# A change to a kernel

A Trainium2 kernel in Tile. Each change is traced through the code before it is run; then its result is given, and at the end why.

## The inputs

From the reference program:

~~~python
kernel_name = 'mk_sandwich_d1_jaxref_r8_52352d'
_drawn_inputs = setup_inputs
def setup_inputs(seed: int=0):
    np.random.seed(seed)
    _w = jnp.asarray
    def _L0_attn_setup():
        import jax, jax.numpy as jnp
        import numpy as np
        import math
        B, T, E = (2, 256, 256)
        G, QPG, D = (4, 4, 128)
        def sinusoidal_pe(t, d, dtype):
            pos = jnp.arange(t, dtype=jnp.float32)[:, None]
            i = jnp.arange(0, d, 2, dtype=jnp.float32)
            inv_freq = jnp.exp(-(jnp.log(10000.0) * i / d))
            ang = pos * inv_freq
            pe = jnp.zeros((t, d), dtype=jnp.float32)
            pe = pe.at[:, 0::2].set(jnp.sin(ang)).at[:, 1::2].set(jnp.cos(ang))
            return pe.astype(dtype)
        key = jax.random.key(seed)
        ks = jax.random.split(key, 6)
        s = lambda fan_in: 1.0 / math.sqrt(fan_in)
        return {'x': jax.random.normal(ks[0], (B, T, E), dtype=jnp.float32), 'wq': jax.random.uniform(ks[1], (E, G * QPG * D), jnp.float32, -s(E), s(E)), 'bq': jax.random.uniform(ks[2], (G * QPG * D,), jnp.float32, -s(E), s(E)), 'wkv': jax.random.uniform(ks[3], (E, 2 * G * D), jnp.float32, -s(E), s(E)), 'bkv': jax.random.uniform(ks[4], (2 * G * D,), jnp.float32, -s(E), s(E)), 'wo': jax.random.uniform(ks[5], (G * QPG * D, E), jnp.float32, -s(G * QPG * D), s(G * QPG * D))}
    _L0_attn_in = _L0_attn_setup()
    def _L0_ffn_setup():
        import jax, jax.numpy as jnp
        import numpy as np
        H = 256
        F = 176
        E = 64
        TOP_K = 6
        CAP = 64
        SCALE = 1.0
        F_SH = 2 * F
        B, S = (1, 256)
        key = jax.random.key(seed)
        ks = jax.random.split(key, 8)
        s = 0.02
        return {'hidden_states': jax.random.normal(ks[0], (B, S, H), jnp.float32), 'gate_w': jax.random.normal(ks[1], (E, H), jnp.float32) * s, 'w_gate': jax.random.normal(ks[2], (E, H, F), jnp.float32) * s, 'w_up': jax.random.normal(ks[3], (E, H, F), jnp.float32) * s, 'w_down': jax.random.normal(ks[4], (E, F, H), jnp.float32) * s, 'sh_gate': jax.random.normal(ks[5], (F_SH, H), jnp.float32) * s, 'sh_up': jax.random.normal(ks[6], (F_SH, H), jnp.float32) * s, 'sh_down': jax.random.normal(ks[7], (H, F_SH), jnp.float32) * s}
    _L0_ffn_in = _L0_ffn_setup()
    _d = {'L0_attn_x': _L0_attn_in['x'], 'L0_attn_wq': _L0_attn_in['wq'], 'L0_attn_bq': _L0_attn_in['bq'], 'L0_attn_wkv': _L0_attn_in['wkv'], 'L0_attn_bkv': _L0_attn_in['bkv'], 'L0_attn_wo': _L0_attn_in['wo'], 'L0_ffn_gate_w': _L0_ffn_in['gate_w'], 'L0_ffn_w_gate': _L0_ffn_in['w_gate'], 'L0_ffn_w_up': _L0_ffn_in['w_up'], 'L0_ffn_w_down': _L0_ffn_in['w_down'], 'L0_ffn_sh_gate': _L0_ffn_in['sh_gate'], 'L0_ffn_sh_up': _L0_ffn_in['sh_up'], 'L0_ffn_sh_down': _L0_ffn_in['sh_down']}
    _x0 = _d['L0_attn_x']
    _d['L0_attn_x'] = jax.random.normal(jax.random.fold_in(jax.random.key(seed), 1), (8, 512, 256), dtype=_x0.dtype)
    del _x0
    return _d
def setup_inputs(seed=0):
    import zlib
    import numpy as np
    out = dict(_drawn_inputs(seed))
    spreads = {}
    factors = {'L0_attn_bq': 2.822,
     'L0_ffn_gate_w': 3.506,
     'L0_ffn_w_gate': 2.861,
     'L0_ffn_w_up': 2.748,
     'L0_ffn_w_down': 2.758}
    for name, (base, spread) in spreads.items():
        noise = np.random.default_rng([zlib.crc32(name.encode()), seed]).standard_normal(out[name].shape)
        drawn = base * np.exp(spread * noise) if base else spread * noise
        out[name] = jnp.asarray(drawn.astype(out[name].dtype))
    for name, factor in factors.items():
        out[name] = (out[name] * factor).astype(out[name].dtype)
    return out
~~~

## The kernel

This version passes the check below. Parts that the changes do not touch are left out, as marked.

~~~python
import itertools
import math
from contextlib import ExitStack
import concourse.bass as bass
import concourse.tile as tile
from concourse import mybir
from concourse._compat import with_exitstack
from concourse.bass import ds, ts
from concourse.masks import make_identity
F32 = mybir.dt.float32
U32 = mybir.dt.uint32
I32 = mybir.dt.int32
BF16 = mybir.dt.bfloat16
AF = mybir.ActivationFunctionType
ALU = mybir.AluOpType
AX = mybir.AxisListType
P = 128
B, T, E = 8, 512, 256
NT = B * T
NI = T // P
BS = 32
AT = [0, 4, 7, 9]
NB = AT[-1] + 1
NC = E // P
G, QPG, D = 4, 4, 128
NH = G * QPG
NX, F, TOPK, CAP = 64, 176, 6, 64
FC = F // 2
NM = NX // 2
FSH = 2 * F
SH_CHUNKS = [(0, 128), (128, 128), (256, 96)]
EPS = 1e-5
NEG = -3.0e38
BIG = 3.0e38
ROW = E + NX
EARLY = 5
ET_ROWS = EARLY * T
LROW = ROW + NX
@with_exitstack
def sandwich_kernel(ctx, tc, x, wq, bq_t, wkv, bk_t, bv, wo, gate_wt, w_gate, w_up, w_down,
                    sh_gate_t, sh_up_t, sh_down_t, pe_t, out):
    nc = tc.nc
    PSUM = bass.MemoryType.PSUM
    const = ctx.enter_context(tc.tile_pool(name="const", bufs=1))
    dram = ctx.enter_context(tc.tile_pool(name="dram", bufs=1, space=bass.MemoryType.DRAM))
    small = ctx.enter_context(tc.tile_pool(name="small", bufs=4))
    ps_s = ctx.enter_context(tc.tile_pool(name="ps_s", bufs=3, space=PSUM))
    ps_m = ctx.enter_context(tc.tile_pool(name="ps_m", bufs=3, space=PSUM))
    ps_o = ctx.enter_context(tc.tile_pool(name="ps_o", bufs=1, space=PSUM))
    ex_d = [dram.tile([P, NI, NB * BS], F32, tag=f"ex{n}_d", name=f"ex{n}_d") for n in range(2)]
    x1_d = dram.tile([NT, E], F32, tag="x1_d", name="x1_d")
    xg_d = dram.tile([ET_ROWS + 1, ROW], F32, tag="xg_d", name="xg_d")
    y_d = dram.tile([2 * (ET_ROWS + CAP), E], F32, tag="y_d", name="y_d")
    lxg_d = dram.tile([NT - ET_ROWS, LROW], F32, tag="lxg_d", name="lxg_d")
    ly_d = dram.tile([NT - ET_ROWS, E], F32, tag="ly_d", name="ly_d")
    ident = const.tile([P, P], F32, tag="ident", name="ident")
    make_identity(nc, ident)
    mhalf = const.tile([P, NI], F32, tag="mhalf", name="mhalf")
    nc.gpsimd.memset(mhalf, -0.5)
    def norm_scales(tiles, name):
        n = len(tiles)
        st = small.tile([P, n, 6], F32, tag="st", name=f"st_{name}")
        for i in range(n):
            nc.vector.bn_stats(st[:, i, :], tiles[i])
        return scales_of(st, n, name)
    def scales_of(st, n, name):
        mv = small.tile([P, n, 2], F32, tag="mv", name=f"mv_{name}")
        for i in range(n):
            nc.vector.bn_aggr(mv[:, i, :], st[:, i, :])
        ve = small.tile([P, n], F32, tag="ve", name=f"ve_{name}")
        nc.vector.tensor_scalar_add(ve, mv[:, :, 1], EPS)
        rs = small.tile([P, n], F32, tag="rs", name=f"rs_{name}")
        nc.gpsimd.tensor_tensor(rs, ve, mhalf[:, :n], ALU.pow)
        return mv, rs
    def shifts(mv, rs, name):
        shift = small.tile([P, NI], F32, tag="shift", name=f"shift_{name}")
        nc.vector.scalar_tensor_tensor(shift, mv[:, :, 0], -1.0, rs, ALU.mult, ALU.mult)
        return shift
    def scale_on_act(dst, src, rs, shift, i):
        nc.scalar.activation(dst, src, AF.Identity, bias=shift[:, i : i + 1], scale=rs[:, i : i + 1])
    def tiles_of(t):
        return [t[:, i, :] for i in range(NI)]
    def rows_of(d, first):
        return d[first : first + T, :].rearrange("(i p) e -> p i e", p=P)
    def normalize(dst, src, mv, rs, i):
        nc.vector.tensor_scalar(dst, src, mv[:, i, 0:1], rs[:, i : i + 1], ALU.subtract, ALU.mult)
    def on_act(dst, src):
        nc.scalar.copy(dst, src)
    def on_dve(dst, src):
        nc.vector.tensor_copy(dst, src)
    def transpose_rows(dst, rows, name):
        for c in range(NC):
            pt = ps_s.tile([P, T], F32, tag="s", name=f"pt_{name}_{c}")
            for i in range(NI):
                nc.tensor.transpose(pt[:, ts(i, P)], rows[:, i, ts(c, P)], ident)
            (on_act, on_dve)[c](dst[:, c, :], pt)
    with ExitStack() as part:
        def pool(name, bufs):
            return part.enter_context(tc.tile_pool(name=name, bufs=bufs))
# ... lines 100 to 103 left out
        ET = mybir.EngineType
        order = ExitStack()
        order.enter_context(tc.manual_schedule(engines={ET.PE, ET.DVE, ET.Activation, ET.Pool, ET.SP}))
        def load(ap, shape, name):
            t = wpool.tile(shape, F32, tag=name, name=name)
            nc.sync.dma_start(out=t, in_=ap)
            return t
        def load_x(b):
            t = p2.tile([P, NI, E], F32, tag="x", name=f"x_{b}")
            nc.sync.dma_start(out=t, in_=x[ts(b, T), :].rearrange("(i p) e -> p i e", p=P))
            return t
        x_first = load_x(0)
        wkv_sb = load(wkv.rearrange("(c p) (g k d) -> p c g k d", p=P, g=G, k=2), [P, NC, G, 2, D], "wkv_sb")
        bk_sb = load(bk_t, [D, G], "bk_sb")
        bq_sb = load(bq_t, [D, NH], "bq_sb")
        pe_sb = load(pe_t, [D, T], "pe_sb")
        bv_sb = load(bv.partition_broadcast(P), [P, G * D], "bv_sb")
        wq_sb = load(wq.rearrange("(c p) n -> p c n", p=P), [P, NC, NH * D], "wq_sb")
        wo_sb = load(wo.rearrange("(h d) e -> d h e", d=D), [D, NH, E], "wo_sb")
        sg_sb, su_sb = [wpool.tile([P, NC, FSH + NX // 2], F32, tag=name, name=name) for name in ("sg_sb", "su_sb")]
        for half, (t, w) in enumerate(((sg_sb, sh_gate_t), (su_sb, sh_up_t))):
            nc.sync.dma_start(out=t[:, :, :FSH], in_=w.rearrange("(c p) n -> p c n", p=P))
            nc.sync.dma_start(out=t[:, :, FSH:],
                              in_=gate_wt.rearrange("(c p) n -> p c n", p=P)[:, :, ts(half, NX // 2)])
        sd_sb = wpool.tile([P, len(SH_CHUNKS), E], F32, tag="sd_sb", name="sd_sb")
        for n, (f0, fw) in enumerate(SH_CHUNKS):
            nc.sync.dma_start(out=sd_sb[:fw, n, :], in_=sh_down_t[ds(f0, fw), :])
        mask = wpool.tile([P, T], F32, tag="mask", name="mask")
        nc.gpsimd.memset(mask, 0.0)
        nc.gpsimd.affine_select(out=mask, in_=mask, pattern=[[-1, T]], compare_op=ALU.is_ge,
                                fill=NEG, base=T - P, channel_multiplier=1)
        identb = wpool.tile([P, P], BF16, tag="identb", name="identb")
        nc.vector.tensor_copy(identb, ident)
        keyrow = wpool.tile([P, T // 2], F32, tag="keyrow", name="keyrow")
        for half in range(2):
            nc.gpsimd.iota(keyrow[ts(half, NX), :], pattern=[[-1, T // 2]], base=NT - half * (T // 2),
                           channel_multiplier=0, allow_small_or_imprecise_dtypes=True)
        offs = wpool.tile([P, 1], F32, tag="offs", name="offs")
        own = wpool.tile([P, 1], F32, tag="own", name="own")
        for odd in range(2):
            nc.gpsimd.memset(offs[ts(odd, CAP), :], float(NT + odd * (ET_ROWS + CAP)))
            nc.gpsimd.iota(own[ts(odd, CAP), :], pattern=[[0, 1]], base=0, channel_multiplier=1,
                           allow_small_or_imprecise_dtypes=True)
        ones = wpool.tile([P, P], BF16, tag="ones", name="ones")
        nc.gpsimd.memset(ones, 1.0)
        upto = wpool.tile([P, P], BF16, tag="upto", name="upto")
# ... lines 150 to 152 left out
        places = wpool.tile([P, CAP], F32, tag="places", name="places")
        nc.gpsimd.iota(places, pattern=[[1, CAP]], base=1, channel_multiplier=0,
                       allow_small_or_imprecise_dtypes=True)
        turn = wpool.tile([1, NM], F32, tag="turn", name="turn")
        nc.gpsimd.iota(turn, pattern=[[-1, NM]], base=NM, channel_multiplier=0,
                       allow_small_or_imprecise_dtypes=True)
        def zeros():
            zero = p1.tile([P, ROW], F32, tag="hid", name="zero")
            nc.gpsimd.memset(zero, 0.0)
            nc.sync.dma_start(out=xg_d[ET_ROWS : ET_ROWS + 1, :], in_=zero[0:1, :])
            nc.sync.dma_start(out=y_d[ET_ROWS : ET_ROWS + CAP, :], in_=zero[:CAP, :E])
            yield
            for r in range(ET_ROWS + CAP, 2 * (ET_ROWS + CAP), P):
                n = min(P, 2 * (ET_ROWS + CAP) - r)
                nc.sync.dma_start(out=y_d[r : r + n, :], in_=zero[:n, :E])
                yield
        NK = B * NH
        seqs = {}
        live = {}
        po = {}
        def prepare(b):
            s = seqs[b] = {"kt": []}
            def rows():
                s["x"] = load_x(b) if b else x_first
            def scales():
                s["scales"] = norm_scales(tiles_of(s["x"]), f"a{b}")
            def normal():
                mv, rs = s.pop("scales")
                s["xn"] = p1.tile([P, NI, E], F32, tag="xn", name=f"xn_{b}")
                for i in range(NI):
                    normalize(s["xn"][:, i, :], s["x"][:, i, :], mv, rs, i)
            def turn():
                s["xnt"] = p2.tile([P, NC, T], F32, tag="xnt", name=f"xnt_{b}")
                transpose_rows(s["xnt"], s["xn"], f"a{b}")
            def keys(g):
                pk = ps_m.tile([P, T], F32, tag="m", name=f"pk_{b}_{g}")
                for c in range(NC):
                    nc.tensor.matmul(pk, lhsT=wkv_sb[:, c, g, 0, :], rhs=s["xnt"][:, c, :],
                                     start=c == 0, stop=c == NC - 1)
                kt = p2.tile([D, T], F32, tag="kt", name=f"kt_{b}_{g}", bufs=5)
                nc.vector.scalar_tensor_tensor(kt, pk, bk_sb[:, g : g + 1], pe_sb, ALU.add, ALU.add)
                s["kt"].append(kt)
            def values(i):
                if i == 0:
                    s["v"] = p2.tile([P, NI, G * D], F32, tag="v", name=f"v_{b}")
                pv = ps_m.tile([P, G * D], F32, tag="m", name=f"pv_{b}_{i}")
                for c in range(NC):
                    nc.tensor.matmul(pv, lhsT=s["xnt"][:, c, ts(i, P)], rhs=wkv_sb[:, c, :, 1, :],
                                     start=c == 0, stop=c == NC - 1)
                nc.vector.tensor_add(s["v"][:, i, :], pv, bv_sb)
            yield rows
            yield scales
            yield normal
            yield turn
            for g in range(G):
                yield lambda g=g: keys(g)
            for i in range(NI):
                yield lambda i=i: values(i)
        def queries(k):
            b, h = divmod(k, NH)
            pq = ps_m.tile([P, T], F32, tag="m", name=f"pq_{k}")
            for c in range(NC):
                nc.tensor.matmul(pq, lhsT=wq_sb[:, c, ts(h, D)], rhs=seqs[b]["xnt"][:, c, :],
                                 start=c == 0, stop=c == NC - 1)
            qt = p2.tile([D, T], F32, tag="qt", name=f"qt_{k}")
            nc.vector.scalar_tensor_tensor(qt, pq, bq_sb[:, h : h + 1], pe_sb, ALU.add, ALU.add)
            live[k] = {"qt": qt, "e": []}
        def scores(k, i):
            b, h = divmod(k, NH)
            w, l = (i + 1) * P, live[k]
            if i == 0:
                l["least"] = small.tile([P, NI], F32, tag="least", name=f"least_{k}")
                l["total"] = small.tile([P, NI], F32, tag="total", name=f"total_{k}")
            psc = ps_s.tile([P, T], F32, tag="s", name=f"psc_{k}_{i}")
            nc.tensor.matmul(psc[:, :w], lhsT=l["qt"][:, ts(i, P)], rhs=seqs[b]["kt"][h // QPG][:, :w],
                             start=True, stop=True)
            e = p2.tile([P, w], F32, tag=f"e{i}", name=f"e_{k}_{i}")
            nc.vector.tensor_tensor_reduce(
# ... lines 231 to 235 left out
        def weigh(k):
            l = live[k]
            recip = small.tile([P, NI], F32, tag="recip", name=f"recip_{k}")
            nc.vector.reciprocal(recip, l["total"])
            engine = nc.gpsimd if k < NK - 1 else nc.vector
            for n, e in enumerate(l["e"]):
                engine.tensor_scalar(e, e, recip[:, n : n + 1], 1.0, ALU.mult, ALU.mult)
        def turned(k):
            l = live[k]
            eb = p2.tile([P, NI, NB, BS], F32, tag="eb", name=f"eb_{k}", bufs=1)
            for i in range(NI):
                for js in ([0, 1], [2, 3]):
                    js = [j for j in js if j <= i]
                    if not js:
                        continue
                    at, step = AT[js[0]] + i - js[0], AT[js[-1]] - AT[js[0]] - 1
                    blocks = eb[:, :, at : at + step * (len(js) - 1) + 1 : max(step, 1), :]
                    nc.vector.transpose(
                        blocks.rearrange("p c j t -> p j c t"),
                        l["e"][i][:, js[0] * P : (js[-1] + 1) * P].rearrange("p (j c t) -> p j c t", c=NI, t=BS))
            ex = ex_d[k % 2]
            nc.sync.dma_start(out=ex, in_=eb.rearrange("p c n t -> p c (n t)"))
            l["et"] = p2.tile([P, NI, NB, BS], F32, tag="et", name=f"et_{k}")
            for c in range(NI):
                nc.sync.dma_start(out=l["et"][ts(c, BS)].rearrange("s a n t -> s a (n t)"),
                                  in_=ex[:, c, :].rearrange("(a s) f -> s a f", s=BS))
        def turned_at_once(k):
            l = live[k]
            l["et"] = p2.tile([P, NI, NB, BS], F32, tag="et", name=f"et_{k}")
            for j in range(NI):
                pt = ps_s.tile([P, NI, NI, BS], F32, tag="s", name=f"pe_{k}_{j}")
                for i in range(j, NI):
                    nc.tensor.transpose(pt[:, i - j, :, :].rearrange("p a t -> p (a t)"), l["e"][i][:, ts(j, P)], ident)
                (on_act, on_dve)[j % 2](l["et"][:, :, AT[j] : AT[j] + NI - j, :].rearrange("p a n t -> p n a t"),
                                        pt[:, : NI - j, :, :])
        def mix(k):
            b, h = divmod(k, NH)
            l, g = live[k], h // QPG
            pav = ps_m.tile([P, NI, NI, BS], F32, tag="m", name=f"pav_{k}")
            for j in range(NI):
                nc.tensor.matmul(pav[:, :, j:, :], lhsT=seqs[b]["v"][:, j, ts(g, D)],
                                 rhs=l["et"][:, :, AT[j] : AT[j] + NI - j, :], start=j == 0, stop=j == NI - 1)
            l["ao"] = p2.tile([D, T], F32, tag="ao", name=f"ao_{k}")
            on_act(l["ao"].rearrange("d (i a t) -> d i a t", i=NI, a=NI), pav.rearrange("d a i t -> d i a t"))
        def project(k):
            b, h = divmod(k, NH)
            if h == 0:
                po[b] = [ps_o.tile([P, 2, E], F32, tag=f"o{n}", name=f"po_{b}_{n}") for n in range(2)]
            ao = live.pop(k)["ao"]
            for i in range(NI):
                nc.tensor.matmul(po[b][i // 2][:, i % 2, :], lhsT=ao[:, ts(i, P)], rhs=wo_sb[:, h, :],
                                 start=h == 0 and i % 2 == 0, stop=h == NH - 1, skip_group_check=True)
        keys = [None]
        def best(dst, src):
            for r in range(0, CAP, 8):
                nc.vector.max(dst[:, r : r + 8], src)
                if r + 8 < CAP:
                    nc.vector.match_replace(out=src, in_to_replace=dst[:, r : r + 8], in_values=src,
                                            imm_value=0.0)
                yield
        def route(b, xg, l):
            lg = l.pop("lg")
            pg = ps_m.tile([P, NI, NX], F32, tag="m", name=f"pg_{b}")
            for i in range(NI):
                nc.tensor.transpose(pg[:, i, :], lg[:, ts(i, P)], ident[:NX, :NX])
            most = small.tile([P, NI], F32, tag="most", name=f"most_{b}")
            nc.vector.tensor_reduce(most, pg, AX.X, ALU.max, negate=True)
            sc = p1.tile([P, NI, NX], F32, tag="sc", name=f"sc_{b}")
            total = small.tile([P, NI], F32, tag="gtotal", name=f"gtotal_{b}")
# ... lines 305 to 308 left out
            recip = small.tile([P, NI], F32, tag="grecip", name=f"grecip_{b}")
            nc.vector.reciprocal(recip, total)
            top = small.tile([P, NI, 8], F32, tag="top", name=f"top_{b}")
            left = p1.tile([P, NI, NX], F32, tag="sc", name=f"left_{b}")
# ... lines 313 to 321 left out
            chosen = p1.tile([P, NI, NX], BF16, tag="chosen", name=f"chosen_{b}")
            nc.vector.tensor_scalar(chosen, left, 0.0, None, ALU.is_lt)
            if b >= EARLY:
                yield
                pp = ps_m.tile([P, NI + 1, NX], F32, tag="m", name=f"pp_{b}")
# ... lines 327 to 332 left out
                at = table["places"] = p1.tile([P, NI, NX], F32, tag="sc", name=f"places_{b}")
                nc.vector.tensor_add(at, pp[:, :NI, :], base.unsqueeze(1).to_broadcast([P, NI, NX]))
                nc.vector.tensor_mul(at, at, chosen)
                if b + 1 < B:
                    table["base"] = p1.tile([P, NX], F32, tag="base", name=f"base_{b + 1}", bufs=2)
# ... lines 338 to 344 left out
            pc = ps_m.tile([P, 2, P], F32, tag="m", name=f"pc_{b}")
# ... lines 346 to 348 left out
            if b == 0:
                keys[0] = p2.tile([P, CAP + T // 2], F32, tag="keys", name="keys_0")
# ... lines 351 to 354 left out
            keys[0] = p2.tile([P, CAP + T // 2], F32, tag="keys", name=f"keys_{b + 1}")
            yield
            yield from best(keys[0][:, :CAP], now)
        def tables():
            pm = ps_m.tile([NX, CAP], F32, tag="m", name="pm")
            nc.tensor.matmul(pm, lhsT=ident[:, NX:], rhs=keys[0][:, :CAP], start=True, stop=True)
            both = p1.tile([NX, 2 * CAP], F32, tag="both", name="both")
            nc.vector.tensor_copy(both[:, :CAP], keys[0][:NX, :CAP])
            nc.vector.tensor_copy(both[:, CAP:], pm)
            first = p1.tile([NX, CAP], F32, tag="first", name="first")
# ... lines 365 to 368 left out
            pk = ps_m.tile([P, NM], F32, tag="m", name="pslot")
# ... lines 370 to 372 left out
            none = p1.tile([P, NM], F32, tag="none", name="none")
            nc.vector.tensor_scalar(none, pk, 0.0, own, ALU.is_equal, ALU.mult)
            row = p1.tile([P, NM], F32, tag="row", name="row")
            nc.vector.tensor_scalar(row, pk, 0.0, float(ET_ROWS - NT), ALU.is_equal, ALU.mult)
            nc.vector.tensor_sub(row, row, pk)
            idx = p1.tile([P, NM, 2], U32, tag="idx", name="idx")
# ... lines 379 to 381 left out
        def free_slots():
            first, both = table["first"], p1.tile([NX, 2 * CAP], F32, tag="both", name="taken")
            nc.vector.tensor_scalar(both[:, :CAP], first, 0.0, None, ALU.is_gt)
            taken = p1.tile([NX, 1], F32, tag="taken", name="taken_sum")
            nc.vector.tensor_reduce(taken, both[:, :CAP], AX.X, ALU.add)
            nc.vector.tensor_scalar(both[:, CAP:], ident[:NX, :NX], taken, None, ALU.mult)
            onesf = p1.tile([NX, P], F32, tag="onesf", name="onesf")
            nc.vector.memset(onesf, 1.0)
            room = p1.tile([NX, 1], F32, tag="room", name="room")
            nc.vector.tensor_scalar(room, first[:, CAP - 1 :], 0.0, None, ALU.is_equal)
            yield
            pf = ps_m.tile([P, 2, NX], F32, tag="m", name="pfree")
            nc.tensor.matmul(pf[:, 0, :], lhsT=onesf, rhs=both[:, CAP:], start=True, stop=True)
            nc.tensor.matmul(pf[0:1, 1, :], lhsT=room, rhs=ident[:NX, :NX], start=True, stop=True)
            table["base"] = p1.tile([P, NX], F32, tag="base", name=f"base_{EARLY}", bufs=2)
            nc.vector.tensor_copy(table["base"], pf[:, 0, :])
            any_ = p1.tile([1, NM], F32, tag="any", name="any")
            nc.vector.tensor_reduce(any_, pf[0:1, 1, :].rearrange("o (m k) -> o m k", k=2), AX.X, ALU.max)
            yield
            lst = p1.tile([1, 1 + NM], F32, tag="lst", name="lst")
# ... lines 402 to 410 left out
            work = table["work"] = p1.tile([1, 1 + NM], I32, tag="work", name="work")
            nc.vector.tensor_copy(work[:, 0:1], lst[:, 0:1])
            nc.vector.tensor_scalar(lst[:, 1:], lst[:, 1:], -1.0, float(NM), ALU.mult, ALU.add)
            nc.vector.tensor_scalar_min(work[:, 1:], lst[:, 1:], float(NM - 1))
        table, pairs = {}, {}
        def start_pair(m):
            l = pairs[m] = {"m": m}
            l["gx"] = p3.tile([P, ROW], F32, tag="gx", name=f"gx_{m}", bufs=3)
            nc.gpsimd.indirect_dma_start(
                out=l["gx"], out_offset=None, in_=xg_d[:, :],
                in_offset=bass.IndirectOffsetOnAxis(ap=table["idx"][:, m, 0:1], axis=0))
        def load_gate_up(key):
            l = pairs[key]
            m = l["m"]
            l["wgu"] = p3.tile([P, 2, 2, 2, F], F32, name=f"wgu_{key}", **l.get("wgu_at", {"tag": "wgu"}))
            for k, w in enumerate((w_gate, w_up)):
                nc.sync.dma_start(out=l["wgu"][:, :, k, :, :].rearrange("p e c f -> p e (c f)"),
                                  in_=w[ds(m * 2, 2)].rearrange("e (p c) f -> p e (c f)", p=P))
        def load_down(key):
            l = pairs[key]
            m = l["m"]
            l["wd"] = p3.tile([FC, 2, 2, E], F32, name=f"wd_{key}", **l.get("wd_at", {"tag": "wd"}))
            nc.sync.dma_start(out=l["wd"].rearrange("p e c h -> p e (c h)"),
                              in_=w_down[ds(m * 2, 2)].rearrange("e (p c) h -> p e (c h)", p=FC))
        def turn_rows(key):
            l = pairs[key]
            pt = ps_s.tile([P, 2, P], F32, tag="s", name=f"ptx_{key}")
            rows = l["gx"][:, :E].rearrange("s (p c) -> s c p", c=2)
            for c in range(2):
                nc.tensor.transpose(pt[:, c, :], rows[:, c, :], ident)
            l["gxt"] = p3.tile([P, 2, P], F32, tag="gxt", name=f"gxt_{key}")
            on_dve(l["gxt"], pt)
            l["gw"] = p3.tile([P, 2], F32, tag="gw", name=f"gw_{key}", bufs=4)
            nc.vector.tensor_copy(l["gw"], l["gx"][:, E + 2 * key : E + 2 * key + 2])
        def gate_up(key):
            l = pairs[key]
            pgu = ps_m.tile([P, 2, F], F32, tag="m", name=f"pgu_{key}")
            for c in range(2):
                for e in range(2):
                    nc.tensor.matmul(pgu[ts(e, CAP)], lhsT=l["gxt"][:, c, ts(e, CAP)],
                                     rhs=l["wgu"][:, e, :, c, :], start=c == 0, stop=c == 1)
            l["hid"] = p3.tile([P, F], F32, tag="xhid", name=f"hid_{key}")
            nc.scalar.activation(l["hid"], pgu[:, 0, :], AF.Tanh, scale=0.5)
            l["pgu"] = pgu
        def gate_up_hidden(key):
            l = pairs[key]
            pgu = l.pop("pgu")
            nc.vector.scalar_tensor_tensor(l["hid"], l["hid"], 1.0, pgu[:, 0, :], ALU.add, ALU.mult)
            nc.vector.scalar_tensor_tensor(l["hid"], l["hid"], 0.5, pgu[:, 1, :], ALU.mult, ALU.mult)
        def turn_hidden(key):
            l = pairs[key]
            pt = ps_s.tile([P, 2, P], F32, tag="s", name=f"pth_{key}")
            cols = l["hid"].rearrange("s (p c) -> s c p", c=2)
            for c in range(2):
                nc.tensor.transpose(pt[:FC, c, :], cols[:, c, :], ident)
            l["ht"] = p3.tile([FC, 2, P], F32, tag="ht", name=f"ht_{key}")
            on_dve(l["ht"], pt[:FC])
        def down(key):
            l = pairs[key] if key == "late" else pairs.pop(key)
            pd = ps_m.tile([P, E], F32, tag="m", name=f"pd_{key}")
            for c in range(2):
                for e in range(2):
                    nc.tensor.matmul(pd[ts(e, CAP), :], lhsT=l["ht"][:, c, ts(e, CAP)],
                                     rhs=l["wd"][:, e, c, :], start=c == 0, stop=c == 1)
            dd = p3.tile([P, E], F32, tag="dd", name=f"dd_{key}")
            if key == "late":
                l["dd"] = dd
                on_act(dd, pd)
# ... lines 479 to 482 left out
            nc.gpsimd.indirect_dma_start(
                out=y_d[:, :], out_offset=bass.IndirectOffsetOnAxis(ap=table["idx"][:, key, 1:2], axis=0),
                in_=dd, in_offset=None, compute_op=ALU.add)
        def marks(m, scores, places_, name, pool, tag):
            at = small.tile([P, 2, NI, 2], F32, tag="at", name=f"at_{name}")
            for n, t in enumerate((places_, scores)):
                nc.vector.tensor_copy(at[:, n, :, :], t[:, :, ds(m * 2, 2)])
            t = pool.tile([P, 2, NI, 2, CAP], F32, tag=tag, name=f"marks_{name}")
            shape = [P, NI, 2, CAP]
            nc.vector.tensor_tensor(t[:, 0], at[:, 0].unsqueeze(3).to_broadcast(shape),
                                    places.unsqueeze(1).unsqueeze(1).to_broadcast(shape), ALU.is_equal)
            nc.vector.tensor_tensor(t[:, 1], t[:, 0], at[:, 1].unsqueeze(3).to_broadcast(shape), ALU.mult)
            return t[:, 0].rearrange("p i e c -> p i (e c)"), t[:, 1].rearrange("p i e c -> p i (e c)")
        def gather(key, parts):
            pt = ps_s.tile([P, 2, P], F32, tag="s", name=f"ptx_{key}")
            terms = [(xg[:, i, :E].rearrange("s (p c) -> s c p", c=2), mark[:, i, :])
                     for xg, mark in parts for i in range(NI)]
            for c in range(2):
                for n, (rows, mark) in enumerate(terms):
                    nc.tensor.matmul(pt[:, c, :], lhsT=rows[:, c, :], rhs=mark, start=n == 0, stop=n == len(terms) - 1)
            gxt = pairs[key]["gxt"] = p3.tile([P, 2, P], F32, tag="gxt", name=f"gxt_{key}")
            on_dve(gxt, pt)
        def turn_scores(marked, name, pool, tag, bufs=None):
            pt = ps_s.tile([P, T], F32, tag="s", name=f"pgt_{name}")
            for i in range(NI):
                nc.tensor.transpose(pt[:, ts(i, P)], marked[:, i, :], ident)
            gt = pool.tile([P, T], F32, tag=tag, name=f"gt_{name}", bufs=bufs)
            on_act(gt, pt)
            return gt
        def experts():
            yield from tables()
            yield
            yield from free_slots()
            yield
            for m in range(NM + 5):
                if m < NM:
                    start_pair(m)
                for behind_, step in ((5, down), (4, turn_hidden), (3, gate_up), (2, turn_rows),
                                      (1, load_gate_up), (2, load_down)):
                    if 0 <= m - behind_ < NM:
                        step(m - behind_)
                yield
                if 0 <= m - 3 < NM:
                    gate_up_hidden(m - 3)
                if m == NM + 4:
                    pairs["all"] = True
                yield
        def output(b, y, x1):
            mv, rs = norm_scales(tiles_of(y), f"y{b}")
            yield
            shift = shifts(mv, rs, f"y{b}")
            for i in range(NI):
                scale_on_act(y[:, i, :], y[:, i, :], rs, shift, i)
            for i in range(NI):
                nc.gpsimd.tensor_add(x1[:, i, :], x1[:, i, :], y[:, i, :])
            yield
            nc.sync.dma_start(out=rows_of(out, b * T), in_=x1)
            yield
        def finish(b, tags):
            ys = [q.tile([P, NI, E], F32, tag=tag, name=f"y{n}_{b}") for n, (q, tag) in enumerate(tags[:2])]
            for k in range(2):
                nc.sync.dma_start(out=ys[k], in_=rows_of(y_d, k * (ET_ROWS + CAP) + b * T))
            x1 = residual(b, *tags[2])
            yield
            nc.vector.tensor_add(ys[0], ys[0], ys[1])
            yield from output(b, ys[0], x1)
        def residual(b, q, tag):
            x1 = q.tile([P, NI, E], F32, tag=tag, name=f"x1_{b}")
            nc.sync.dma_start(out=x1, in_=rows_of(x1_d, b * T))
            return x1
        def shared(b, xt2, l, banks="mmmmmm"):
            hid = p1.tile([P, len(SH_CHUNKS), T], F32, tag="hid", name=f"hid_{b}")
            banks = iter(banks)
            for n, (f0, fw) in reversed(list(enumerate(SH_CHUNKS))):
                mw = min(P, fw + NX // 2)
                pgu = []
                for w_sb, name in ((sg_sb, "psg"), (su_sb, "psu")):
                    tag = next(banks)
                    pp = {"m": ps_m, "s": ps_s}[tag].tile([P, T], F32, tag=tag, name=f"{name}_{b}_{n}")
                    for c in range(NC):
                        nc.tensor.matmul(pp[:mw, :], lhsT=w_sb[:, c, ds(f0, mw)], rhs=xt2[:, c, :],
                                         start=c == 0, stop=c == NC - 1)
                    pgu.append(pp)
                if fw < P:
                    l["lg"] = p1.tile([NX, T], F32, tag="y", name=f"lg_{b}")
                    on_act(l["lg"][: NX // 2, :], pgu[0][fw:, :])
                    on_act(l["lg"][NX // 2 :, :], pgu[1][fw:, :])
                gs = p2.tile([P, T], F32, tag="gs", name=f"gs_{b}_{n}", bufs=1)
                nc.scalar.activation(gs[:fw, :], pgu[0][:fw, :], AF.Tanh, scale=0.5)
                yield
                nc.vector.scalar_tensor_tensor(gs[:fw, :], gs[:fw, :], 1.0, pgu[0][:fw, :], ALU.add, ALU.mult)
                nc.vector.scalar_tensor_tensor(hid[:fw, n, :], gs[:fw, :], 0.5, pgu[1][:fw, :], ALU.mult, ALU.mult)
                yield
            def products(i, py, first, last):
                for n, (f0, fw) in enumerate(SH_CHUNKS):
                    nc.tensor.matmul(py, lhsT=hid[:fw, n, ts(i, P)], rhs=sd_sb[:fw, n, :], start=first and n == 0,
                                     stop=last and n == len(SH_CHUNKS) - 1, skip_group_check=True)
            if b == B - 1:
                l["py"] = [ps_o.tile([P, 2, E], F32, tag=f"o{n}", name=f"py_{b}_{n}") for n in range(2)]
                for i in range(NI):
                    products(i, l["py"][i // 2][:, i % 2, :], i % 2 == 0, False)
                yield
                return
            y = l["y"] = p1.tile([P, NI, E], F32, tag="y", name=f"y_{b}")
            for n in range(2):
                py = ps_m.tile([P, 2, E], F32, tag="m", name=f"py_{b}_{n}")
                for k in range(2):
                    i = 2 * n + k
                    products(i, py[:, k, :], k == 0, b < EARLY)
                    if b >= EARLY:
                        nc.tensor.matmul(py[:, k, :], lhsT=l["gt"][:, ts(i, P)], rhs=l["dd"], start=False, stop=True,
                                         skip_group_check=True)
                on_act(y[:, ts(n, 2), :], py)
            yield
            nc.sync.dma_start(out=rows_of(y_d, b * T) if b < EARLY else rows_of(ly_d, b * T - ET_ROWS), in_=y)
            yield
        def feed_forward(b):
            xt, sums = seqs[b]["x"], po.pop(b)
            l = {}
            def copies():
                l["o"] = p1.tile([P, NI, E], F32, tag="xn", name=f"o_{b}")
                for n in range(2):
                    nc.scalar.copy(l["o"][:, ts(n, 2), :], sums[n])
            def scales(src, name):
                l["scales"] = norm_scales(tiles_of(src), f"{name}{b}")
            def residual_sums():
                mv, rs = l.pop("scales")
                for i in range(NI):
                    normalize(l["o"][:, i, :], l["o"][:, i, :], mv, rs, i)
                for i in range(NI):
                    nc.gpsimd.tensor_add(xt[:, i, :], xt[:, i, :], l["o"][:, i, :])
            def store():
                nc.sync.dma_start(out=rows_of(x1_d, b * T), in_=xt)
            def rows():
                mv, rs = l.pop("scales")
                l["xg"] = p1.tile([P, NI, ROW], F32, tag="xg", name=f"xg_{b}")
                for i in range(NI):
                    normalize(l["xg"][:, i, :E], xt[:, i, :], mv, rs, i)
            def turn():
                l["xt2"] = p1.tile([P, NC, T], F32, tag="xt2", name=f"xt2_{b}")
                transpose_rows(l["xt2"], l["xg"], f"f{b}")
            def gate():
                l["r"] = route(b, l["xg"], l)
                next(l["r"])
            def shared_gate():
                l["f"] = shared(b, l["xt2"], l, "mmmmss" if b == B - 2 else "mmmmmm")
                next(l["f"])
            def go(which, n=1):
                return lambda: [next(l[which]) for _ in range(n)]
# ... lines 632 to 642 left out
            def mark():
                l["marks"] = marks(table["m"], l["xg"][:, :, E:ROW], table["places"], b, p1, "y")
            def gather_rows():
                gather("late", [(l["xg"], l["marks"][0])])
                l["gt"] = turn_scores(l.pop("marks")[1], b, *((p1, "xn") if b == EARLY else (p2, "kt", 5)))
            def begin_output():
                x1 = residual(b, p1, "xn") if b == EARLY else xt
                l["out"] = output(b, l["y"], x1)
                next(l["out"])
            def down_late():
                down("late")
                l["dd"] = pairs["late"]["dd"]
            steps |= {
                "10A": go("r"), "10B": mark, "10D": gather_rows, "11D": lambda: gate_up("late"),
                "12A": lambda: gate_up_hidden("late"), "12D": lambda: turn_hidden("late"), "13A": down_late,
            }
            if b < B - 2:
                return steps | {"13B": go("f"), "13D": lambda: [next(l["f"]), begin_output()],
                                "14B": go("out"), "15A": go("out")}
            steps["shared"], steps["output"] = go("f"), lambda: next(l["out"]) if "out" in l else begin_output()
            return steps
        def last_part(before, spare):
            b, xt, sums = B - 1, seqs[B - 1]["x"], po.pop(B - 1)
            l = {}
            shared6, output6 = before["shared"], before["output"]
# ... lines 668 to 672 left out
            two = p2.tile([P, 2, NI * E], F32, tag="v", name="o_xt2")
            o, xt2 = two[:, 0].rearrange("p (i e) -> p i e", i=NI), two[:, 1].rearrange("p (c t) -> p c t", c=NC)
            st = small.tile([P, NI, 6], F32, tag="st", name=f"st_f{b}")
            for i in range(NI):
# ... lines 677 to 681 left out
            shift = shifts(mv, rs, f"f{b}")
            nc.sync.dma_start(out=rows_of(x1_d, b * T), in_=xt)
            xg = p1.tile([P, NI, ROW], F32, tag="xg", name=f"xg_{b}")
            for i in range(NI):
                if i % 2:
                    scale_on_act(xg[:, i, :E], xt[:, i, :], rs, shift, i)
                else:
                    normalize(xg[:, i, :E], xt[:, i, :], mv, rs, i)
            transpose_rows(xt2, xg, f"f{b}")
            f = shared(b, xt2, l, "msmsms")
            next(f)
            r = route(b, xg, l)
            next(r)
            shared6()
            next(r)
            next(r)
            next(r)
            marked = marks(table["m"], xg[:, :, E:ROW], table["places"], b, p2, "xnt")
            next(f)
            next(f)
            gather("late", [(xg, marked[0])])
            gt = turn_scores(marked[1], b, p2, "kt", 5)
            next(f)
            gate_up("late")
            next(f)
            gate_up_hidden("late")
            next(f)
            turn_hidden("late")
            next(f)
            down("late")
            py = l["py"]
            for i in range(NI):
                nc.tensor.matmul(py[i // 2][:, i % 2, :], lhsT=gt[:, ts(i, P)], rhs=pairs["late"]["dd"],
                                 start=False, stop=True, skip_group_check=True)
            shared6()
            output6()
            output6()
            mv, rs = norm_scales([py[i // 2][:, i % 2, :] for i in range(NI)], f"y{b}")
            y = p2.tile([P, NI, E], F32, tag="xnt", name=f"y_{b}")
            for n in range(2):
                nc.scalar.copy(y[:, ts(n, 2), :], py[n])
            nc.sync.dma_start(out=rows_of(ly_d, b * T - ET_ROWS), in_=y)
            shift = shifts(mv, rs, f"y{b}")
            for i in range(NI):
                scale_on_act(o[:, i, :], py[i // 2][:, i % 2, :], rs, shift, i)
                nc.vector.tensor_add(xt[:, i, :], xt[:, i, :], o[:, i, :])
                if i % 2:
                    nc.sync.dma_start(out=rows_of(out, b * T)[:, i - 1 : i + 1, :], in_=xt[:, i - 1 : i + 1, :])
            for _ in spare:
                pass
            output6()
        EARLY_TAGS = [(p3, "wgu"), (p3, "wd")]
        def finish_early():
            rows = [finish(b, EARLY_TAGS + [[(p1, "xn"), (p2, "xnt")][b % 2]]) for b in range(EARLY)]
            yield
            for t in range(2 * EARLY + 2):
                for b in range(EARLY):
                    if 0 <= t - 2 * b < 4:
                        next(rows[b])
                yield
        for u in prepare(0):
            u()
        queries(0)
        behind, ahead = {}, iter(())
        routed, zeroing = experts(), zeros()
        twice, finishing = False, False
        FIRST_FREE = (EARLY + 1) * NH + 6
        def side(s, place):
            behind.pop(f"{s}{place}", lambda: None)()
        for k in range(NK):
            b, s = divmod(k, NH)
            active = k >= EARLY * NH + 14
            scores(k, 0)
            scores(k, 1)
            if 0 <= k - 1 < NK - 2:
                turned(k - 1)
            if twice and not finishing:
                next(routed, None)
            scores(k, 2)
            scores(k, 3)
# ... lines 762 to 764 left out
            side(s, "A")
            if k >= 3:
                project(k - 3)
            side(s, "B")
            if active:
                next(routed, None)
            if s == 7:
                next(ahead, lambda: None)()
            if k + 1 < NK:
                queries(k + 1)
            if k >= 2:
                mix(k - 2)
            if active and not finishing:
                next(routed, None)
            if not b:
                next(zeroing, None)
                next(zeroing, None)
            if k == FIRST_FREE:
                work = table["work"]
                table["rest"] = nc.values_load(work[0:1, 0:1], min_val=0, max_val=NM - 1)
                table["m"] = nc.values_load(work[0:1, 1:2], (ET.DVE, ET.SP), min_val=0, max_val=NM - 1)
                pairs["late"] = {"m": table["m"], "wgu_at": {"tag": "wgu_late", "bufs": 1},
                                 "wd_at": {"tag": "wd_late", "bufs": 1}}
                load_gate_up("late")
                load_down("late")
            if s == 2 and b:
                behind = feed_forward(b - 1)
            side(s, "D")
            if s == 5 and b + 1 < B:
                ahead = prepare(b + 1)
            u = next(ahead, None) if 5 <= s else None
            if u:
                u()
            twice = active and k > EARLY * NH + NH
            if twice and not finishing:
                next(routed, None)
            if active and not finishing and "all" in pairs:
                routed, finishing = finish_early(), True
        mix(NK - 2)
        project(NK - 3)
# ... lines 805 to 810 left out
        with tc.For_i(0, table["rest"], 1) as n:
            m = nc.values_load(table["work"][0:1, ds(n + 2, 1)], (ET.DVE, ET.SP), min_val=0, max_val=NM - 1)
            pairs["late"] = {"m": m}
            load_gate_up("late")
            load_down("late")
            parts, gts = [], []
            for b in range(EARLY, B):
                q, tag = [(p1, "hid"), (p2, "v"), (p2, "v")][b - EARLY]
                xg = q.tile([P, NI, LROW], F32, tag=tag, name=f"rest_xg_{b}")
                nc.sync.dma_start(out=xg, in_=rows_of(lxg_d, b * T - ET_ROWS))
                q, tag = [(p1, "y"), (p2, "x"), (p2, "x")][b - EARLY]
                mark, marked = marks(m, xg[:, :, E:ROW], xg[:, :, ROW:], f"rest_{b}", q, tag)
                parts.append((xg, mark))
                gts.append(turn_scores(marked, f"rest_{b}", p2, "kt", 5))
            gather("late", parts)
            gate_up("late")
            gate_up_hidden("late")
            turn_hidden("late")
            down("late")
            for b in range(EARLY, B):
                y = p2.tile([P, NI, E], F32, tag="xnt", name=f"rest_y_{b}")
                nc.sync.dma_start(out=y, in_=rows_of(ly_d, b * T - ET_ROWS))
                for i in range(NI):
                    py = ps_m.tile([P, E], F32, tag="m", name=f"rest_py_{b}_{i}")
                    nc.tensor.matmul(py, lhsT=gts[b - EARLY][:, ts(i, P)], rhs=pairs["late"]["dd"], start=True, stop=True)
                    nc.vector.tensor_add(y[:, i, :], y[:, i, :], py)
                nc.sync.dma_start(out=rows_of(ly_d, b * T - ET_ROWS), in_=y)
                for _ in output(b, y, residual(b, p1, "xn")):
                    pass
def _positions():
    import numpy as np
    f = np.float32
    inv = np.exp(-(np.log(f(10000.0)) * np.arange(0, D, 2, dtype=f) / f(D))).astype(f)
    ang = np.arange(T, dtype=f)[:, None] * inv
    pe = np.zeros((T, D), f)
    pe[:, 0::2], pe[:, 1::2] = np.sin(ang), np.cos(ang)
    return pe.T
def kernel(**inputs):
# ... lines 849 to 872 left out
    for name, v in ins.items():
        v = np.ascontiguousarray(v)
        arrays[f"in_{name}"] = v
        args.append(nc.dram_tensor(f"in_{name}", v.shape, mybir.dt.from_np(v.dtype), kind="ExternalInput").ap())
    args.append(nc.dram_tensor("out_dram", (NT, E), F32, kind="ExternalOutput").ap())
# ... lines 878 to 882 left out
~~~

## The check

Each version is built for the chip and then run in the instruction-level simulator with its race detector on. The run must end, and the outputs must be finite and agree with the reference within bounds. A version can fail by a data race, a semaphore race, a deadlock, NaN or inf, wrong values, a read of memory that it has not written, or a refusal by the build. The simulator fills memory that was never written with NaN and refuses most reads of bytes that still belong to an earlier tile. Tile gives a tile its slot at its first write; tiles of one tag take their slots in the order in which the code first writes them, while other ready work may be reordered; a deadlock over slots is found when the kernel is built. The race detector takes semaphore waits and drains, with what follows from them, as order. Queue order serves between TensorE's matmuls and transposes, except in the row-tile case below; on another engine it does not order a compute instruction's write after an earlier compute instruction's read, whatever the distance. It also counts as data races, when nothing orders them, two engines on one PSUM bank and 32-partition quadrant, reads included; two matmuls from different row tiles of one tiling mode into one bank and quadrant; and two Pool instructions in which different Q7 cores both read or both write the same 16 partitions, the cores being counted from each operand's start partition. A wait on an engine's compute instruction covers its earlier compute instructions. Most reads of SBUF or PSUM bytes last written under another tensor's name are refused, padding included.

## Change 1, to the kernel above

~~~diff
--- before.py
+++ after.py
@@ -33,6 +33,7 @@
 NEG = -3.0e38
 BIG = 3.0e38
 ROW = E + NX
+WARM = 28
 EARLY = 5
 ET_ROWS = EARLY * T
 LROW = ROW + NX
@@ -113,12 +114,16 @@
             nc.sync.dma_start(out=t, in_=x[ts(b, T), :].rearrange("(i p) e -> p i e", p=P))
             return t
         x_first = load_x(0)
+        warm = ps_s.tile([P, T], F32, tag="s", name="warm")
+        for n in range(WARM):
+            nc.tensor.matmul(warm[:, :P], lhsT=ident, rhs=ident, start=True, stop=True)
         wkv_sb = load(wkv.rearrange("(c p) (g k d) -> p c g k d", p=P, g=G, k=2), [P, NC, G, 2, D], "wkv_sb")
         bk_sb = load(bk_t, [D, G], "bk_sb")
         bq_sb = load(bq_t, [D, NH], "bq_sb")
         pe_sb = load(pe_t, [D, T], "pe_sb")
         bv_sb = load(bv.partition_broadcast(P), [P, G * D], "bv_sb")
-        wq_sb = load(wq.rearrange("(c p) n -> p c n", p=P), [P, NC, NH * D], "wq_sb")
+        wq_sb = [load(wq[:, ts(g, QPG * D)].rearrange("(c p) n -> p c n", p=P), [P, NC, QPG * D], f"wq_sb{g}")
+                 for g in range(G)]
         wo_sb = load(wo.rearrange("(h d) e -> d h e", d=D), [D, NH, E], "wo_sb")
         sg_sb, su_sb = [wpool.tile([P, NC, FSH + NX // 2], F32, tag=name, name=name) for name in ("sg_sb", "su_sb")]
         for half, (t, w) in enumerate(((sg_sb, sh_gate_t), (su_sb, sh_up_t))):
@@ -212,7 +217,7 @@
             b, h = divmod(k, NH)
             pq = ps_m.tile([P, T], F32, tag="m", name=f"pq_{k}")
             for c in range(NC):
-                nc.tensor.matmul(pq, lhsT=wq_sb[:, c, ts(h, D)], rhs=seqs[b]["xnt"][:, c, :],
+                nc.tensor.matmul(pq, lhsT=wq_sb[h // QPG][:, c, ts(h % QPG, D)], rhs=seqs[b]["xnt"][:, c, :],
                                  start=c == 0, stop=c == NC - 1)
             qt = p2.tile([D, T], F32, tag="qt", name=f"qt_{k}")
             nc.vector.scalar_tensor_tensor(qt, pq, bq_sb[:, h : h + 1], pe_sb, ALU.add, ALU.add)
@@ -420,18 +425,18 @@
                 out=l["gx"], out_offset=None, in_=xg_d[:, :],
                 in_offset=bass.IndirectOffsetOnAxis(ap=table["idx"][:, m, 0:1], axis=0))
         def load_gate_up(key):
-            l = pairs[key]
+            l, queue = pairs[key], nc.sync if key == "late" else nc.scalar
             m = l["m"]
             l["wgu"] = p3.tile([P, 2, 2, 2, F], F32, name=f"wgu_{key}", **l.get("wgu_at", {"tag": "wgu"}))
             for k, w in enumerate((w_gate, w_up)):
-                nc.sync.dma_start(out=l["wgu"][:, :, k, :, :].rearrange("p e c f -> p e (c f)"),
-                                  in_=w[ds(m * 2, 2)].rearrange("e (p c) f -> p e (c f)", p=P))
+                queue.dma_start(out=l["wgu"][:, :, k, :, :].rearrange("p e c f -> p e (c f)"),
+                                in_=w[ds(m * 2, 2)].rearrange("e (p c) f -> p e (c f)", p=P))
         def load_down(key):
-            l = pairs[key]
+            l, queue = pairs[key], nc.sync if key == "late" else nc.scalar
             m = l["m"]
             l["wd"] = p3.tile([FC, 2, 2, E], F32, name=f"wd_{key}", **l.get("wd_at", {"tag": "wd"}))
-            nc.sync.dma_start(out=l["wd"].rearrange("p e c h -> p e (c h)"),
-                              in_=w_down[ds(m * 2, 2)].rearrange("e (p c) h -> p e (c h)", p=FC))
+            queue.dma_start(out=l["wd"].rearrange("p e c h -> p e (c h)"),
+                            in_=w_down[ds(m * 2, 2)].rearrange("e (p c) h -> p e (c h)", p=FC))
         def turn_rows(key):
             l = pairs[key]
             pt = ps_s.tile([P, 2, P], F32, tag="s", name=f"ptx_{key}")
@@ -517,8 +522,8 @@
             for m in range(NM + 5):
                 if m < NM:
                     start_pair(m)
-                for behind_, step in ((5, down), (4, turn_hidden), (3, gate_up), (2, turn_rows),
-                                      (1, load_gate_up), (2, load_down)):
+                for behind_, step in ((5, down), (3, gate_up), (4, turn_hidden), (2, turn_rows),
+                                      (1, load_gate_up), (3, load_down)):
                     if 0 <= m - behind_ < NM:
                         step(m - behind_)
                 yield
@@ -691,6 +696,8 @@
             f = shared(b, xt2, l, "msmsms")
             next(f)
             r = route(b, xg, l)
+            for _ in spare:
+                pass
             next(r)
             shared6()
             next(r)
@@ -727,8 +734,6 @@
                 nc.vector.tensor_add(xt[:, i, :], xt[:, i, :], o[:, i, :])
                 if i % 2:
                     nc.sync.dma_start(out=rows_of(out, b * T)[:, i - 1 : i + 1, :], in_=xt[:, i - 1 : i + 1, :])
-            for _ in spare:
-                pass
             output6()
         EARLY_TAGS = [(p3, "wgu"), (p3, "wd")]
         def finish_early():
@@ -739,15 +744,22 @@
                     if 0 <= t - 2 * b < 4:
                         next(rows[b])
                 yield
-        for u in prepare(0):
+        units = list(prepare(0))
+        rest = {"0B": units[9:10], "0D": units[10:11], "1B": units[11:12], "1D": units[5:6], "2B": units[6:7],
+                "3B": units[7:8]}
+        for u in units[:5] + units[8:9]:
             u()
         queries(0)
+        assert len(units) == 12
         behind, ahead = {}, iter(())
         routed, zeroing = experts(), zeros()
         twice, finishing = False, False
         FIRST_FREE = (EARLY + 1) * NH + 6
         def side(s, place):
             behind.pop(f"{s}{place}", lambda: None)()
+            if not b:
+                for u in rest.get(f"{s}{place}", ()):
+                    u()
         for k in range(NK):
             b, s = divmod(k, NH)
             active = k >= EARLY * NH + 14
@@ -768,7 +780,7 @@
             side(s, "B")
             if active:
                 next(routed, None)
-            if s == 7:
+            if s in ((8, 14) if b == EARLY + 1 else (7,)):
                 next(ahead, lambda: None)()
             if k + 1 < NK:
                 queries(k + 1)
@@ -792,7 +804,7 @@
             side(s, "D")
             if s == 5 and b + 1 < B:
                 ahead = prepare(b + 1)
-            u = next(ahead, None) if 5 <= s else None
+            u = next(ahead, None) if 5 <= s and (s != 6 or b != EARLY + 1) else None
             if u:
                 u()
             twice = active and k > EARLY * NH + NH
~~~

### Trace

1. The diff, in order.
 - `WARM = 28`, plus a `warm` tile in `ps_s` tag "s" with 28 matmuls of `ident` by `ident`.
 - `wq_sb` becomes four tiles `wq_sb0..3`; `queries` indexes `wq_sb[h // QPG]`.
 - `load_gate_up` and `load_down` use `nc.scalar` for integer keys and `nc.sync` for "late" (tags "wgu", "wd").
 - The step list puts `gate_up` before `turn_hidden` and moves `load_down` from 2 to 3 behind.
 - `last_part` drains `spare` earlier.
 - `prepare(0)` is split, with six units run from `side`.
 - For b = 6, the units of `prepare(7)` are spaced differently.

2. Warm matmuls. `ident` is written by `make_identity` before them, so no unwritten byte is read. The output `warm[:, :P]` is 128 fp32 columns, within one bank. Each matmul has `start=True`, and all are TensorE writes from one full-array tile. PSUM writes land in issue order, as the Trainium skill's PSUM page states. Does the never-read tile hold its slot? Its only accessors are those matmuls, so it is released after them. The first `pt_a0` takes another of the three "s" slots in any case. Nothing reads `warm`, so its values reach no output.

3. The `wq` split. The old tile held 2·2048·4 = 16384 B per partition; four tiles of 2·512·4 = 4096 B make the same 16384 B. For h = 0: tile 0, columns 0..127. For h = 6: tile 1, columns 256..383, which are global 768..895, equal to 6·128. For h = 15: tile 3, columns 384..511, global 1920..2047. Each is written by its own `load` before `queries(0)`. Addresses and values agree.

4. Weight loads on ACT. The conditional binds only to the second element of `l, queue = pairs[key], nc.sync if key == "late" else nc.scalar`. Does a register `m` reach ACT, where it was never loaded? `values_load` names `(ET.DVE, ET.SP)`, but those uses have key "late" and go to `nc.sync`; integer keys have a Python `m`. A plain DMA from ACT is HWDGE, and ACT and SP are the permitted pair, so the operand is legal.

5. Can an ACT load wait for something behind it on ACT? The default `bufs` of `p3` is in left-out lines. The explicit `bufs=3` for "gx" and `bufs=4` for "gw" suggest a smaller default, so 2 is taken for the trip.
 - m = 1: `load_gate_up(0)`, a fresh slot.
 - m = 3: `gate_up(0)`, then `turn_rows(1)`, `load_gate_up(2)`, `load_down(0)`. `wgu_2` needs `wgu_0` released, and its reader `gate_up(0)` is earlier in the same trip.
 - m = 10: `down(5)`, `gate_up(7)`, `turn_hidden(6)`, `turn_rows(8)`, `load_gate_up(9)`, `load_down(7)`. `wgu_9` needs `gate_up(7)`; `wd_7` needs `down(5)`; both are earlier.
 - m = 34: `load_down(31)` needs `down(29)`, earlier; m = 36 runs `down(31)`.
 
 With the former distance of 2, `wd_8` at m = 10 would have needed `down(6)` in the next trip; the new distance removes that forward wait. Tile's tracked dependencies order the load after the PE reads and the reads after the load.

6. `gate_up` before `turn_hidden`. At m = 10, `hid_7` is created while `hid_6` is still to be read, so two "xhid" slots are needed to keep ACT from waiting. `hid_5` was read by `turn_hidden(5)` at m = 9. One slot would make ACT wait for a PE transpose that itself follows PE work already issued and feeding that same tanh. That would be trouble only if the default were 1. The pool line is not printed; but `wgu` is loaded two trips ahead of its use, which fits 2 and not 1. PSUM: `pgu` stays in "m" until `gate_up_hidden` after the yield, and the order within "m" (`pd`, `pgu`) and within "s" (`pth`, `ptx`) is unchanged.

7. Split of `prepare(0)`. The generator yields 4 + 4 + 4 = 12 units: 0 to 3 setup, 4 to 7 keys, 8 to 11 values, matching the assert. `units[:5] + units[8:9]` runs setup, `keys(0)` and `values(0)`, which allocates `s["v"]`. `side` reads `b` from the enclosing scope, set by `divmod` before each call.
 - k = 0: `values(1)` at B, `values(2)` at D.
 - k = 1: `values(3)` at B, `keys(1)` at D.
 - k = 2: `keys(2)` at B; k = 3: `keys(3)` at B.
 
 Is `v` complete before its first reader? `mix(0)` runs at k = 2, after 1B. Is `kt[1]` present for `scores(4, 0)`? It was appended at 1D; `kt[2]` and `kt[3]` come before k = 8 and 12, in list order. Each deferred "m" tile is consumed by DVE right after its matmuls, so three slots rotate.

8. The b = 6 spacing. Normal: s = 5, 6 one unit each, s = 7 two, s = 8..15 one each: 12. For b = 6: s = 5 `rows`; s = 6 none; s = 7 `scales`; s = 8 `normal` and `turn`; s = 9..12 keys; s = 13 `values(0)`; s = 14 `values(1)` and `values(2)`; s = 15 `values(3)`. That is 12 as well.
 
 Does `queries(112)` at k = 111 find `xnt_7`? It was written at s = 8. `mix(112)` runs at k = 114, after `v_7` is full.
 
 Tag "xn": `xn_7` is written and read at s = 8, before `gt_5` at 10D and `x1_5` at 13D, so the order of these three is unchanged. `o_5` is in steps partly left out.
 
 Tag "kt", five slots: `kt_7_3` at s = 12 needs `kt_6_2`, last read by the scores of s = 11.

9. The moved `spare` drain. Its caller's lines are left out; `finish_early` is the likely generator. Counting about 80 steps of `experts` from k = 94 puts its start near k = 116, with one trip per k afterwards, so the tail is probably the last steps of b = 4 in "xn", "wgu" and "wd". `last_part` keeps `o` and `xt2` in "v" and `xg` in "xg". If a tail used "xnt", it would now precede `marked` and `y_7` there and be released by its store to `out`. Live PSUM tiles of `shared` are not touched: the tail does SBUF arithmetic and SP transfers. Its inputs `y_d` and `x1_d` were written by instructions already issued, so no wait points forward.

10. Weighing. Counts, head indices and first writes all close. The riskiest new access is the ACT-queued write of "wgu" and "wd" over slots that PE still reads. It is closed by Tile's tracked dependencies, which order the load after the PE reads; in the new tuple `(5, down), (3, gate_up)` precede `(1, load_gate_up), (3, load_down)`, so that wait does not point forward. The residual risk is the unprinted depth of `p3`: a single "xhid" slot would give a slot deadlock at build. The printed lines favour a depth of two, so the forecast is a pass.

Verdict before the run: it passes the check (chance of passing: 83 in 100).

### Result

The version passed the check. It also gave the right result on a Trainium2 chip.

## Why change 1 passed

A near version read memory that it had not written, or went out of bounds:

~~~text
RuntimeError: Attempt to read data for sbuf tensor v_7_8977 (id: 1676) accessed memory that's potentially conflicting with
  - v_5_5641 (line 202, id: 1047)
~~~

From that version to this one:

~~~diff
--- before.py
+++ after.py
@@ -781,5 +781,5 @@
             if active:
                 next(routed, None)
-            if s == (8 if b == EARLY + 1 else 7):
+            if s in ((8, 14) if b == EARLY + 1 else (7,)):
                 next(ahead, lambda: None)()
             if k + 1 < NK:
~~~

It could most easily have broken in the respaced `prepare(7)`. It yields 12 units, and all must run before block 6 ends, because `mix(112)` at k = 114 reads `v_7` for every `j`.

For b = 6 the skip `(s != 6 or b != EARLY + 1)` takes one unit away. `if s in ((8, 14) if b == EARLY + 1 else (7,)):` gives two extra calls. That makes rows at s = 5, scales at 7, normal and turn at 8, keys at 9 to 12, `values(0)` at 13, `values(1)` and `values(2)` at 14, and `values(3)` at 15.

The near version had the extra call only at 8, so 11 units ran and `values(2)` fell at s = 15. In block 7 `ahead` is not replaced and is next called at s = 5, so `values(3)` would come at k = 117, three trips after `mix(112)`. Its quarter of `v_7` still held `v_5`, the conflict that the message names. The message gives no reading instruction; `mix(112)` is the likely one.

The rule that refuses bytes of an earlier tile is the check's own, shown by the message; the count comes from the code.

The trace in hindsight. The forecast was right. Step 8 decided it: recounted, its 12 units, `values(3)` at s = 15 and `mix(112)` at k = 114 all hold, and they close the near version's fault. No step that the forecast rests on is false. Step 10's slot deadlock from a single "xhid" slot does not follow from the pair of step 6: `turn_hidden(6)`, whose transposes would free the slot, does not wait for the tanh of `gate_up(7)`.

Step 10 ranks the ACT-queued weight loads as riskiest, while the near run broke on the unit count of step 8. Steps 5 and 6 assume two slots in `p3`, whose pool line is left out. Step 9 guesses the `spare` tail from partly printed generators. The pass settles that no slot deadlock arises at build and that the earlier drain is sound; it does not show the depth of `p3`.

To carry over. When calls that advance a generator are moved or skipped per block, count every trip's calls against the units it yields, and check that the last unit runs before the first read of what it writes.
